# A change to a kernel

A Trainium2 kernel in raw Bass. Each change is traced through the code before it is run; then its result is given, and at the end why.

## The inputs

From the reference program:

~~~python
kernel_name = 'mk_adaln_d2_jaxref_r4_a1eb0f'
~~~

The reference program's inputs, by name, type and shape:

~~~text
L0_attn_x: float32 [8, 512, 256]
L0_attn_Wq: float32 [256, 256]
L0_attn_bq: float32 [256]
L0_attn_Wk: float32 [256, 16]
L0_attn_bk: float32 [16]
L0_attn_Wv: float32 [256, 16]
L0_attn_bv: float32 [16]
L0_attn_Wo: float32 [256, 256]
L0_attn_bo: float32 [256]
L0_ffn_Wg: float32 [256, 16]
L0_ffn_bg: float32 [16]
L0_ffn_w1: float32 [16, 256, 256]
L0_ffn_b1: float32 [16, 1]
L0_ffn_w2: float32 [16, 256, 256]
L0_ffn_b2: float32 [16, 1]
L0_ffn_w3: float32 [16, 256, 256]
L0_ffn_b3: float32 [16, 1]
L0_c: float32 [8, 256]
L0_wmod: float32 [256, 1536]
L1_attn_qkv_w: float32 [256, 768]
L1_attn_qkv_b: float32 [768]
L1_attn_out_w: float32 [256, 256]
L1_attn_out_b: float32 [256]
L1_ffn_cn_w1: float32 [256, 256]
L1_ffn_cn_b1: float32 [256]
L1_ffn_cn_w2: float32 [256, 128]
L1_ffn_cn_b2: float32 [128]
L1_ffn_cn_w3: float32 [128, 64]
L1_ffn_cn_b3: float32 [64]
L1_ffn_cn_w4: float32 [64, 1]
L1_ffn_cn_b4: float32 [1]
L1_ffn_gc_w1: float32 [256, 128]
L1_ffn_gc_b1: float32 [128]
L1_ffn_gc_w2: float32 [128, 64]
L1_ffn_gc_b2: float32 [64]
L1_ffn_gc_w3: float32 [64, 1]
L1_ffn_gc_b3: float32 [1]
L1_ffn_adaptive_range: float32 [1]
L1_c: float32 [8, 256]
L1_wmod: float32 [256, 1536]
~~~

## The kernel

This version passes the check below. Parts that the changes do not touch are left out, as marked.

~~~python
from contextlib import ExitStack
import numpy as np
import concourse.bass as bass
from concourse import mybir
F32 = mybir.dt.float32
BF16 = mybir.dt.bfloat16
U32 = mybir.dt.uint32
ALU = mybir.AluOpType
ACT = mybir.ActivationFunctionType
AX_X = mybir.AxisListType.X
P = 128
B, T, C = 8, 512, 256
NT = T // P
KC = C // P
H, HD = 16, 16
# ... lines 16 to 23 stand in the diff
def shape_constants():
    c = np.zeros((P, C_END), np.float32)
    i = np.arange(P)
# ... lines 27 to 50 left out
        self.sem, self.per = sem, per
    def done(self, q, n):
        return q.n * self.per + 2 * self.per + n
    def before(self, q, n, back=1):
        return q.n * self.per + (2 - back) * self.per + n
def settle(eng, passed):
    eng.sem_inc(passed, 1)
class Chain:
    def __init__(self, eng, signal, passed):
        self.eng, self.counter, self.passed, self.q, self.n = eng, signal, passed, None, 0
# ... lines 61 to 64 left out
    def link(self, ins):
        self.n += 1
        ins.then_inc(self.counter.sem, 1)
        self.eng.wait_ge(self.counter.sem, self.counter.done(self.q, self.n))
        settle(self.eng, self.passed)
# ... lines 70 to 72 left out
def prologue_order():
# ... lines 74 to 80 left out
    late = [("qT", i, half) for i in (2, 3) for half in range(2)]
# ... lines 82 to 92 left out
def probs_order(i):
    steps = []
# ... lines 95 to 101 left out
def attention_order():
    first = probs_order(1)
    side = probs_order(0) + first[:3]
# ... lines 105 to 111 left out
def attention_merged():
# ... lines 113 to 115 left out
    head, late = prologue_order()
# ... lines 117 to 119 left out
def index_of(order, kinds):
    steps = [s for s in order if s[0] in kinds]
    return {s: n for n, s in enumerate(steps)}, len(steps)
def setup_phase(nc, m):
    with ExitStack() as ctx:
        def sb(name, shape, dt=F32):
            return ctx.enter_context(nc.sbuf_tensor(name, shape, dt))
        def sem(name):
            return ctx.enter_context(nc.semaphore(name))
        cT = sb("cT", [P, 2, KC, B])
        wmod = sb("wmod", [P, 2, KC, 6 * C])
        eneg = sb("eneg", [P, 2, KC, B])
        silu = sb("silu", [P, 2, KC, B])
# ... lines 133 to 139 stand in the diff
        w_loaded = [sem(f"setup_wmod_loaded{n}") for n in range(2)]
        exp_done = sem("setup_exp_done")
        silu_ready = sem("silu_ready")
        rows_ready = sem("mod_rows_psum")
        cols_ready = sem("mod_cols_psum")
# ... lines 145 to 147 left out
        with nc.Block() as block:
            @block.sync
            def _(sp):
# ... lines 151 to 154 left out
                for dst, src in m.att_weights:
                    sp.dma_start(dst[:], src).then_inc(m.att_w_loaded, 16)
                sp.dma_start(m.x_in[:, 0], m.d["x"][0:NT].rearrange("i p c -> p i c")).then_inc(m.in_loaded[0], 16)
                sp.wait_ge(rows_final, 1)
                sp.dma_start(m.mod_rows, rows[:]).then_inc(stored, 16)
# ... lines 160 to 165 left out
            def _(act):
                act.wait_ge(c_loaded, 16)
                act.activation(eneg[:], cT[:], ACT.Exp, scale=-1.0).then_inc(exp_done, 1)
# ... lines 169 to 175 stand in the diff
                        last = pe.matmul(ps_row[:, place * C:(place + width) * C], silu[:, l, k, :],
                                         wmod[:, l, k, first * C:(first + width) * C], start=k == 0, stop=k == KC - 1)
                last.then_inc(rows_ready, 1)
                for l in range(2):
                    for j in range(12):
                        for k in range(KC):
                            last = pe.matmul(ps_col[:, (12 * l + j) * B:(12 * l + j + 1) * B],
                                             wmod[:, l, k, j * P:(j + 1) * P], silu[:, l, k, :],
                                             start=k == 0, stop=k == KC - 1)
                last.then_inc(cols_ready, 1)
            @block.vector
            def _(dve):
                count = [0]
                def link(ins):
                    count[0] += 1
                    ins.then_inc(chain, 1)
                    dve.wait_ge(chain, count[0])
# ... lines 193 to 205 left out
                link(dve.tensor_copy(rows[:], ps_row[:, 0:ROWS * C]))
                def scale(v):
                    link(dve.tensor_scalar(v, v, 1.0, None, ALU.add))
                def gate(v, tmp):
                    a, s = tmp
                    link(dve.scalar_tensor_tensor(out=a, in0=v, scalar=-1.0, in1=v, op0=ALU.mult, op1=ALU.max))
# ... lines 212 to 220 stand in the diff
                link(dve.tensor_copy(m.modT[:].rearrange("p l j b -> p (l j b)"), ps_col))
                cv = m.modT[:].rearrange("p l (g v k) b -> p l g v k b", g=2, v=3)
                for l in range(2):
                    scale(cv[:, l, :, 1])
                    gate(cv[:, l, :, 2], (ctmp[:, 0, l], ctmp[:, 1, l]))
ATT_ACT = ("mT", "oC", "h2T", "lg")
ATT_DVE = ("oT", "pr")
# ... lines 228 to 235 left out
        self.moments = new("att_moments", NT)
        self.cols = new("att_mod_cols", 1)
# ... lines 238 to 241 left out
        self.xn = new("att_xn_ready", NT)
# ... lines 243 to 246 left out
        self.first = new("att_first_parts_ready", NT)
# ... lines 248 to 264 left out
        self.rstd = new("att_rstd_ready", 1)
# ... lines 266 to 270 left out
def attention_phase(nc, m):
    pro, att = sum(prologue_order(), []), sum(attention_order(), [])
    merged = attention_merged()
    pa_use, _ = index_of(pro, PRO_ACT)
    aa_use, n_aa = index_of(att, ATT_ACT)
    pd_use, _ = index_of(pro, PRO_DVE)
    ad_use, _ = index_of(att, ATT_DVE)
# ... lines 278 to 280 left out
    SR, TR, PR = 2, 2, 8
# ... lines 282 to 286 left out
    with ExitStack() as ctx:
        def sb(name, shape, dt=F32):
            return ctx.enter_context(nc.sbuf_tensor(name, shape, dt))
        def sem(name):
            return ctx.enter_context(nc.semaphore(name))
        k6T, v32, mhalf = m.k6T, m.v32, m.mhalf
        wqkv, wo, wg, bqkv, bo, bg = (dst for dst, _ in m.att_weights)
        x_in, in_loaded, w_loaded = m.x_in, m.in_loaded, m.att_w_loaded
        rowb = sb("rowb", [P, 2, 3, C])
        cols = sb("cols", [P, 4])
# ... lines 297 to 299 left out
        mv = sb("mv", [P, NT, 2])
        rstd = sb("rstd", [P, NT])
        vtmp = sb("vtmp", [P, NT])
        xn = sb("xn", [P, NT, C])
        hT = sb("hT", [P, KC, T])
# ... lines 305 to 328 left out
        ps_t = m.psum[:, SR:SR + TR, :]
        ps_o = m.psum[:, 4, :]
        ps_2act = m.psum[:, 5:7, :]
        ps_dve = m.psum[:, 7, :]
        ident = m.const[:, C_IDENT:C_IDENT + P]
# ... lines 334 to 349 left out
        with nc.Block() as block:
# ... lines 351 to 378 left out
            def _(pool):
                pro_chain, att_chain = Chain(pool, g.pool_pro, m.passed), Chain(pool, g.pool_att, m.passed)
                def step(q, s):
# ... lines 382 to 390 left out
                    if s[0] == "kT":
# ... lines 392 to 396 left out
                        for i in range(NT):
                            ins = pool.tensor_tensor(x_in[:, q.s, i, :], x_in[:, q.s, i, :], gbo[:], ALU.add)
# ... lines 399 to 405 left out
                    if s[0] == "qkv":
# ... lines 407 to 413 left out
                        src = qkv[:, i, 0:C + HD].rearrange("p (h d) -> p h d", d=HD)
# ... lines 415 to 444 left out
            def _(dve):
                pro_chain, att_chain = Chain(dve, g.dve_pro, m.passed), Chain(dve, g.dve_att, m.passed)
                max_chain = Chain(dve, g.max_steps, m.passed)
                def step(q, s):
# ... lines 449 to 451 left out
                        dve.wait_ge(g.pa_drain.sem, g.pa_drain.before(q, pa_use[("hT", 1)] + 1))
# ... lines 453 to 471 left out
                    if s[0] == "sp":
# ... lines 473 to 479 left out
                        if i == NT - 1:
                            for place, part in enumerate((0, 3, 5, 0, 3, 0)):
                                ins = dve.tensor_copy(k6[:, :, place * HD:(place + 1) * HD], q6[:, :, H, part, :])
# ... lines 483 to 589 left out
                            act.wait_ge(g.ad_drain.sem, g.ad_drain.done(q, ad_use[("oT", i - 2)] + 1))
                        else:
                            act.wait_ge(g.ad_drain.sem, g.ad_drain.before(q, ad_use[("oT", i + 2)] + 1))
# ... lines 593 to 597 left out
                            act.wait_ge(g.ad_fill.sem, g.ad_fill.done(q, ad_use[("pr", i - 2)] + 1))
                        else:
                            act.wait_ge(g.ad_fill.sem, g.ad_fill.before(q, ad_use[("pr", i + 2)] + 1))
# ... lines 601 to 636 left out
                        pe.wait_ge(g.pa_drain.sem, g.pa_drain.done(q, pa_use[("hT", 1)] + 1))
# ... lines 638 to 718 left out
                        pe.wait_ge(g.ad_drain.sem, g.ad_drain.done(q, ad_use[("oT", i)] + 1))
# ... lines 720 to 748 left out
def routing_phase(nc, m):
    with ExitStack() as ctx:
        def sb(name, shape, dt=F32):
            return ctx.enter_context(nc.sbuf_tensor(name, shape, dt))
        def sem(name):
            return ctx.enter_context(nc.semaphore(name))
# ... lines 755 to 790 left out
                def link(ins):
                    count[0] += 1
                    ins.then_inc(chain, 1)
                    dve.wait_ge(chain, count[0])
# ... lines 795 to 837 left out
def expert_phase(nc, m):
    g = m.exp
    with ExitStack() as ctx:
        def sb(name, shape, dt=F32):
            return ctx.enter_context(nc.sbuf_tensor(name, shape, dt))
        def sem(name):
            return ctx.enter_context(nc.semaphore(name))
# ... lines 845 to 848 left out
        tok = sb("expert_tokens", [P, 2, 4, C])
# ... lines 850 to 857 left out
        ps_t, ps_1, ps_2 = m.psum[:, 0:2, :], m.psum[:, 2:4, :], m.psum[:, 4:6, :]
        ps_3 = m.psum[:, 6:8, :].rearrange("p b (i c) -> p (b i) c", i=2)
        rows = m.x1_d.rearrange("i p c -> (i p) c")
        tokens = m.h2_d.rearrange("i p c -> (i p) c")
        ident = m.const[:, C_IDENT:C_IDENT + P]
# ... lines 863 to 924 left out
                def turn(q, k, tiles=range(4)):
                    if k == 0 and tiles[0] == 0:
                        pe.wait_ge(gathered[q.s], q.it * 64 + 64)
                        pe.wait_ge(g.t_act.sem, g.t_act.before(q, 1))
                    if k == 1:
                        pe.wait_ge(g.t_dve.sem, g.t_dve.before(q, 1))
                    for i in tiles:
                        ins = pe.transpose(ps_t[:, k, i * P:(i + 1) * P], tok[:, q.s, i, k * P:(k + 1) * P], ident)
                        if i == 3:
                            ins.then_inc(g.t_fill.sem, 1)
# ... lines 935 to 1029 left out
        late = [[], [("PV", i - 1), ("oE", i - 1)], [("oT", i - 1)]] if i else [[]] * 3
# ... lines 1031 to 1045 left out
        self.moments = new("lin_moments", NT)
        self.cols = new("lin_mod_cols", 1)
        self.pool_steps = new("lin_pool_steps", 1 + 3 + 3)
        self.rstd = new("lin_rstd_ready", 1)
        self.xn = new("lin_xn_ready", NT)
# ... lines 1051 to 1070 left out
        self.dve_steps = new("lin_vector_steps", 2 * NT)
        self.x3_store = new("lin_x3_stored", 16 * NT)
def linear_phase(nc, m):
# ... lines 1074 to 1079 left out
    AR, SR = 2, 8
    g = m.lin
    with ExitStack() as ctx:
        def sb(name, shape, dt=F32):
            return ctx.enter_context(nc.sbuf_tensor(name, shape, dt))
        def sem(name):
            return ctx.enter_context(nc.semaphore(name))
# ... lines 1087 to 1094 left out
        x_in = sb("l_x", [P, 2, NT, C])
        rowb = sb("l_rows", [P, 2, C])
        cols = sb("l_cols", [P, 4])
# ... lines 1098 to 1100 left out
        mv = sb("l_mv", [P, NT, 2])
        rstd = sb("l_rstd", [P, NT])
        vtmp = sb("l_vtmp", [P, NT])
        xn = sb("l_xn", [P, NT, C])
        hT = sb("l_hT", [P, KC, T])
# ... lines 1106 to 1121 left out
        ps_o = m.psum[:, 3, :]
# ... lines 1123 to 1125 left out
        ident = m.const[:, C_IDENT:C_IDENT + P]
# ... lines 1127 to 1129 left out
        ready = sem("lin_constants_ready")
        in_loaded = [sem(f"lin_inputs_loaded{s}") for s in range(2)]
# ... lines 1132 to 1146 left out
        with nc.Block() as block:
# ... lines 1148 to 1163 left out
            def _(pool):
                chain = Chain(pool, g.pool_steps, m.passed)
                def step(q, s):
# ... lines 1167 to 1178 left out
                    if s == ("hT", 1):
# ... lines 1180 to 1182 left out
                        for i in range(NT):
                            ins = pool.tensor_tensor(x_in[:, q.s, i, :], x_in[:, q.s, i, :], gbo[:], ALU.add)
# ... lines 1185 to 1203 left out
            def _(dve):
                chain = Chain(dve, g.dve_steps, m.passed)
                def step(q, s):
# ... lines 1207 to 1246 left out
                    if s[0] == "oT":
# ... lines 1248 to 1251 left out
                        src = ps_dve.rearrange("p (h d) -> p h d", h=H)
# ... lines 1253 to 1276 left out
            def _(act):
                def step(q, s):
                    if s[0] == "hT":
# ... lines 1280 to 1283 left out
                        act.activation(hT[:, k, :], ps_act, ACT.Identity, bias=cols[:, k:k + 1],
                                       scale=cols[:, KC + k:KC + k + 1]).then_inc(g.pa_drain.sem, 1)
                    if s[0] == "qk":
# ... lines 1287 to 1289 left out
                        act.activation(rt[:, n % 2, :], ps_qk[:, n % 2, :], ACT.Relu, bias=bneg[:, n:n + 1],
                                       scale=-1.0).then_inc(g.qk_relu.sem, 1)
# ... lines 1292 to 1302 left out
                            act.wait_ge(g.ad_drain.sem, g.ad_drain.done(q, ad_use[("oT", i - 2)] + 1))
                        else:
                            act.wait_ge(g.ad_drain.sem, g.ad_drain.before(q, ad_use[("oT", i + 2)] + 1))
# ... lines 1306 to 1310 left out
                            act.wait_ge(g.ad_fill.sem, g.ad_fill.done(q, ad_use[("pr", i - 2)] + 1))
                        else:
                            act.wait_ge(g.ad_fill.sem, g.ad_fill.before(q, ad_use[("pr", i + 2)] + 1))
                        act.activation(oNT[:, i % 2].rearrange("p k t -> p (k t)"), ps_act[:, 0:KC * P],
                                       ACT.Copy).then_inc(g.aa_drain.sem, 1)
                act.wait_ge(ready, 2)
                program(act, step)
            @block.tensor
            def _(pe):
# ... lines 1320 to 1328 left out
                def step(q, s):
                    if s[0] == "hT":
                        k = s[1]
                        pe.wait_ge(g.xn.sem, g.xn.done(q, NT))
# ... lines 1333 to 1364 left out
                    if s[0] == "A":
# ... lines 1366 to 1370 left out
                        at, t = 32 * r, slice(i * P, (i + 1) * P)
# ... lines 1372 to 1410 left out
                    if s[0] == "oC":
                        i = s[1]
                        pe.wait_ge(g.ad_drain.sem, g.ad_drain.done(q, ad_use[("oT", i)] + 1))
# ... lines 1414 to 1426 left out
                pe.wait_ge(ready, 2)
                program(pe, step, enter)
CYCLES = 3
def coupling_projections(q):
# ... lines 1431 to 1460 stand in the diff
    with ExitStack() as ctx:
        def sb(name, shape, dt=F32):
            return ctx.enter_context(nc.sbuf_tensor(name, shape, dt))
        def sem(name):
            return ctx.enter_context(nc.semaphore(name))
        w1 = sb("c_w1", [P, 2, KC, C])
# ... lines 1467 to 1470 left out
        g1w = sb("c_g1", [P, KC, P])
        g2w = sb("c_g2", [P, 64])
        g3w = sb("c_g3", [64, P])
        bias = sb("c_bias", [P, 9])
# ... lines 1475 to 1493 stand in the diff
        gs3 = sb("c_gs3", [P, 2])
        coef = sb("c_coef", [P, 2, 2])
        pr = sb("c_projected", [P, 2, 2, 2, KC, T])
        a1 = sb("c_a1", [P, 2, 2, KC, T])
        a2 = sb("c_a2", [P, 2, T])
        a3 = sb("c_a3", [P, T])
        th = sb("c_th", [P, 2, T])
        cc = sb("c_cc", [P, 2, T])
        pre = sb("c_pre", [P, 2, KC, T])
        tmp = sb("c_tmp", [P, KC, T])
        tht = sb("c_th_tokens", [P, CYCLES, NT, 2])
        ct = sb("c_cc_tokens", [P, CYCLES, NT, 2])
        al2 = sb("c_alpha2", [P, NT, 2])
        be2 = sb("c_beta2", [P, NT, 2])
# ... lines 1508 to 1520 stand in the diff
        ready = sem("cpl_constants_ready")
        in_loaded = [sem(f"cpl_inputs_loaded{s}") for s in range(3)]
        stats = sem("cpl_stats")
        moments = sem("cpl_moments")
        pool_steps = sem("cpl_pool_steps")
        rstd_ready = sem("cpl_rstd_ready")
        cols_ready = sem("cpl_mod_cols")
        xn_ready = sem("cpl_xn_ready")
        x_fill = sem("cpl_turned_filled")
        x_drain = sem("cpl_turned_drained")
# ... lines 1531 to 1537 left out
        l3 = sem("cpl_layer3_ready")
        l4_fill = sem("cpl_layer4_filled")
        l4 = sem("cpl_layer4_ready")
        tok_fill = sem("cpl_tokens_filled")
# ... lines 1542 to 1550 stand in the diff
                for s in order:
                    if s[0] == "ln":
                        q = s[1]
# ... lines 1554 to 1574 stand in the diff
                def link(ins):
                    count[0] += 1
                    ins.then_inc(pool_steps, 1)
                    pool.wait_ge(pool_steps, count[0])
                    settle(pool, m.passed)
                def step(s):
                    if s[0] == "st":
                        q = s[1]
# ... lines 1583 to 1621 stand in the diff
                    step(s)
            @block.vector
            def _(dve):
                count = [0]
                def signed(ins):
                    count[0] += 1
                    ins.then_inc(dve_steps, 1)
                    return count[0]
                def link(ins):
                    dve.wait_ge(dve_steps, signed(ins))
# ... lines 1632 to 1658 stand in the diff
                        dve.tensor_scalar(coef[:, q % 2, :], gs3[:], half[:, 3:4], 0.1, ALU.mult, ALU.add).then_inc(coef_ready, 1)
                    if s[0] == "up":
# ... lines 1661 to 1664 left out
                        link(dve.tensor_scalar(cc[:, a, :], th[:, a, :], half[:, 2:3], coef[:, q % 2, a:a + 1], ALU.mult, ALU.add))
                        dst = tmp[:] if c else pre[:, a]
                        if c == 0:
                            dve.wait_ge(pr_drain, pr_use[("PR", q, a, 1, 1)] + 1)
                        steps = [signed(dve.tensor_tensor(dst[:, k, :], pr[:, q % 2, a, 1, k, :], cc[:, a, :], ALU.mult))
                                 for k in range(KC)]
                        for k in range(KC):
                            dve.wait_ge(dve_steps, steps[k])
                            base = pre[:, a, k, :] if c else pr[:, q % 2, a, 0, k, :]
                            dve.tensor_tensor(pre[:, a, k, :], base, dst[:, k, :], ALU.add).then_inc(pre_ready, 1)
# ... lines 1675 to 1679 left out
                    if s[0] == "fin":
                        q = s[1]
                        dve.wait_ge(tok, CYCLES * (q + 1))
                        for a in range(2):
                            ins = dve.tensor_scalar(ct[:, :, :, a], tht[:, :, :, a], half[:, 2:3], coef[:, q % 2, a:a + 1],
                                                    ALU.mult, ALU.add)
                        link(ins)
                        dve.tensor_tensor(prod[:, 0], ct[:, 0], ct[:, 1], ALU.mult)
                        link(dve.tensor_tensor(be2[:], ct[:, 0], ct[:, 1], ALU.add))
                        dve.tensor_scalar(al2[:], prod[:, 0], -1.0, 1.0, ALU.mult, ALU.add)
# ... lines 1690 to 1714 stand in the diff
                dve.tensor_scalar(w1[:, 1, 0, :], w1[:, 0, 1, :], nsgn[:, 0:1], None, ALU.mult)
                dve.tensor_scalar(w1[:, 1, 1, :], w1[:, 0, 0, :], sgn, None, ALU.mult)
                dve.tensor_scalar(half[:, 0:1], bias[:, 4:5], 0.5, None, ALU.mult)
                dve.tensor_scalar(half[:, 1:2], bias[:, 7:8], 0.5, None, ALU.mult)
                dve.tensor_scalar(half[:, 2:3], bias[:, 8:9], 0.3, None, ALU.mult)
                dve.tensor_scalar(half[:, 3:4], bias[:, 8:9], 0.7, None, ALU.mult).then_inc(ready, 1)
                dve.wait_ge(ready, 2)
                for s in order:
                    step(s)
# ... lines 1724 to 1739 stand in the diff
                            act.activation(gs2[:], src[0:64], ACT.Gelu, bias=bias[0:64, 6:7]).then_inc(x_drain, 1)
                        if n == 3:
                            if q:
                                act.wait_ge(coef_ready, q)
                            act.activation(gs3[:], src, ACT.Tanh, bias=half[:, 1:2], scale=0.5).then_inc(x_drain, 1)
                    if s[0] == "PR":
                        _, q, a, w, h = s
                        act.wait_ge(pr_fill, pr_use[s] + 1)
                        src = ps_1[:, pr_use[s] % 2]
                        if w == 0:
                            act.activation(a1[:, q % 2, a, h, :], src, ACT.Gelu, bias=bias[:, h:h + 1])
                        act.activation(pr[:, q % 2, a, w, h, :], src, ACT.Copy).then_inc(pr_drain, 1)
                    if s[0] == "L2":
                        _, q, c, a = s
                        act.wait_ge(l2_fill, l2_use[s] + 1)
                        act.activation(a2[:, a, :], ps_2[:, a, :], ACT.Gelu, bias=bias[:, 2:3]).then_inc(l2, 1)
                    if s[0] == "L3":
                        _, q, c = s
                        act.wait_ge(l3_fill, CYCLES * q + c + 1)
                        act.activation(a3[:], ps_3, ACT.Gelu, bias=bias[:, 3:4]).then_inc(l3, 1)
                    if s[0] == "L4":
                        _, q, c = s
                        for a in range(2):
                            act.wait_ge(l4_fill, 4 * q + 2 * c + a + 1)
                            act.activation(th[:, a, :], ps_2[:, a, :], ACT.Tanh, bias=half[:, 0:1], scale=0.5).then_inc(l4, 1)
                    if s[0] == "tok":
# ... lines 1766 to 1772 stand in the diff
                        _, q, c, a = s
                        for k in range(KC):
                            act.wait_ge(pre_ready, 8 * q + 4 * c + 2 * a + k + 1)
                            act.activation(a1[:, q % 2, a, k, :], pre[:, a, k, :], ACT.Gelu, bias=bias[:, k:k + 1]).then_inc(l1, 1)
                act.wait_ge(ready, 2)
                for s in order:
                    step(s)
            @block.tensor
            def _(pe):
# ... lines 1782 to 1805 stand in the diff
                        n = pr_use[s]
                        pe.wait_ge(x_drain, x_use[("hT", q, a, 1)] + 1)
# ... lines 1808 to 1814 stand in the diff
                        _, q, c, a = s
                        if c:
                            pe.wait_ge(l4, 4 * q + 2 * (c - 1) + a + 1)
                        elif q:
                            pe.wait_ge(l2, l2_use[("L2", q - 1, CYCLES - 1, a)] + 1)
                        for k in range(KC):
                            if c:
                                pe.wait_ge(l1, 8 * q + 4 * (c - 1) + 2 * a + k + 1)
                            else:
                                pe.wait_ge(pr_drain, pr_use[("PR", q, a, 0, k)] + 1)
                            last = pe.matmul(ps_2[:, a, :], w2[:, k, :], a1[:, q % 2, a, k, :], start=k == 0, stop=k == KC - 1)
                        last.then_inc(l2_fill, 1)
# ... lines 1827 to 1833 stand in the diff
                                             tile_position=(0, 64 * a))
                        last.then_inc(l3_fill, 1)
                    if s[0] == "L4":
                        _, q, c = s
                        pe.wait_ge(l3, CYCLES * q + c + 1)
                        for a in range(2):
                            pe.matmul(ps_2[:, a, :], w4[64 * a:64 * a + 64, :], a3[64 * a:64 * a + 64, :], start=True, stop=True,
                                      tile_position=(64 * a, 0)).then_inc(l4_fill, 1)
# ... lines 1842 to 1852 stand in the diff
INPUTS = {
    "const": (P, C_END), "x": (B * NT, P, C), "cT": (P, 2, KC, B), "wmod": (P, 2, KC, 6 * C),
# ... lines 1855 to 1862 left out
def build(nc, d, out):
    m = Shared()
    m.d, m.primed = d, []
    with ExitStack() as ctx:
# ... lines 1867 to 1870 left out
        def sb(name, shape, dt=F32):
            return ctx.enter_context(nc.sbuf_tensor(name, shape, dt))
        def dram(name, shape):
            return nc.dram_tensor(name, shape, F32, kind="Internal").ap()
        m.passed = ctx.enter_context(nc.semaphore("waits_passed"))
# ... lines 1876 to 1878 left out
        m.out_t = out.rearrange("b (i p) c -> (b i) p c", p=P)
# ... lines 1880 to 1883 left out
        m.modT = sb("modT", [P, 2, 12, B])
        m.psum = ctx.enter_context(nc.psum_tensor("psum", [P, 8, 512], F32))
        m.mod_rows = dram("mod_rows", (B, ROWS * C))
# ... lines 1887 to 1890 left out
        with ExitStack() as inner:
# ... lines 1892 to 1894 left out
            m.x_in = inner.enter_context(nc.sbuf_tensor("x_in", [P, 2, NT, C], F32))
            m.in_loaded = [inner.enter_context(nc.semaphore(f"att_inputs_loaded{s}")) for s in range(2)]
            m.att_w_loaded = inner.enter_context(nc.semaphore("att_weights_loaded"))
# ... lines 1898 to 1912 left out
def pack(i):
    def rows(v, n=P):
# ... lines 1915 to 1955 left out
~~~

## The check

Each version is built for the chip and then run in the instruction-level simulator with its race detector on. The run must end, and the outputs must be finite and agree with the reference within bounds. A version can fail by a data race, a semaphore race, a deadlock, NaN or inf, wrong values, a read of memory that it has not written, or a refusal by the build. The simulator fills memory that was never written with NaN and refuses most reads of bytes that still belong to an earlier tile.

## Change 1, to the kernel above

~~~diff
--- before.py
+++ after.py
@@ -16,8 +16,7 @@
 E, TOPK = 16, 64
 EPS = 1e-5
 NEG = -1e30
-ROWS, ROW_GATE_A, ROW_SHIFT_B, ROW_SCALE_B, ROW_GATE_B, ROW_GATE_L1 = 8, 0, 1, 2, 3, 4
-ROW_SHIFT_C, ROW_SCALE_C, ROW_GATE_C = 5, 6, 7
+ROWS, ROW_GATE_A, ROW_SHIFT_B, ROW_SCALE_B, ROW_GATE_B, ROW_GATE_L1 = 5, 0, 1, 2, 3, 4
 HG = 4
 C_IDENT, C_NEGS, C_NEGT, C_KEEP, C_BD, C_SEQ, C_SGN, C_PARITY, C_ROPE = 0, 128, 256, 384, 512, 768, 769, 770, 772
 C_END = C_ROPE + NT * 2 * HD
@@ -133,7 +132,7 @@
         rows = sb("rows", [B, ROWS * C])
         rtmp = sb("rtmp", [B, 2, C])
         ctmp = sb("ctmp", [P, 2, 2, 2, KC, B])
-        ps_row = m.psum[0:B, 0:4, :].rearrange("b n f -> b (n f)")
+        ps_row = m.psum[0:B, 0:3, :].rearrange("b n f -> b (n f)")
         ps_col = m.psum[:, 6, 0:2 * 12 * B]
         loaded = sem("setup_loaded")
         c_loaded = sem("setup_c_loaded")
@@ -169,7 +168,7 @@
             @block.tensor
             def _(pe):
                 pe.wait_ge(silu_ready, 1)
-                for l, first, place, width in ((0, 2, 0, 2), (0, 4, 2, 2), (1, 2, 4, 2), (1, 4, 6, 2)):
+                for l, first, place, width in ((0, 2, 0, 2), (0, 4, 2, 2), (1, 2, 4, 1)):
                     if first == 2:
                         pe.wait_ge(w_loaded[l], 16)
                     for k in range(KC):
@@ -212,9 +211,8 @@
                     link(dve.tensor_scalar(a, a, 0.25, None, ALU.max))
                     link(dve.tensor_scalar(s, v, 0.0, 2.0, ALU.is_ge, ALU.mult))
                     link(dve.scalar_tensor_tensor(out=v, in0=s, scalar=-1.0, in1=a, op0=ALU.add, op1=ALU.mult))
-                for n in (ROW_SCALE_B, ROW_SCALE_C):
-                    scale(rows[:, n * C:(n + 1) * C])
-                for n in (ROW_GATE_A, ROW_GATE_B, ROW_GATE_L1, ROW_GATE_C):
+                scale(rows[:, ROW_SCALE_B * C:(ROW_SCALE_B + 1) * C])
+                for n in (ROW_GATE_A, ROW_GATE_B, ROW_GATE_L1):
                     gate(rows[:, n * C:(n + 1) * C], (rtmp[:, 0], rtmp[:, 1]))
                 dve.sem_inc(rows_final, 1)
                 dve.wait_ge(cols_ready, 1)
@@ -1431,30 +1429,33 @@
     return [("PR", q, a, w, h) for a in range(2) for w in range(2) for h in range(KC)]
 def coupling_order():
     turn = lambda q: [("hT", q, a, k) for a in range(2) for k in range(KC)]
-    order = [("ln", 0), ("ln", 1), ("ln", 2), ("st", 0), ("xn", 0, 0), ("xn", 0, 1)] + turn(0)
-    order += [("g", 0, 1), ("PR", 0, 0, 0, 0), ("PR", 0, 0, 0, 1), ("g", 0, 2), ("PR", 0, 1, 0, 0), ("PR", 0, 1, 0, 1),
-              ("g", 0, 3), ("st", 1)]
+    order = [("ln", 0), ("ln", 1), ("ln", 2), ("st", 0), ("xn", 0)] + turn(0)
+    order += [("g", 0, 1)] + [("PR", 0, 0, 0, h) for h in range(KC)] + [("g", 0, 2), ("diag", 0)]
+    order += [("PR", 0, 1, 0, h) for h in range(KC)] + [("g", 0, 3), ("st", 1)]
     late = [("PR", 0, a, 1, h) for a in range(2) for h in range(KC)]
     pairs = B // 2
     for q in range(pairs):
-        nxt = q + 1 < pairs
-        fill = turn(q + 1) + [("g", q + 1, n) for n in (1, 2, 3)] if nxt else []
-        pr = coupling_projections(q + 1) if nxt else []
-        side = late + [s for s in fill if s[0] == "hT"]
-        order += [("x0", q, 0), ("x0", q, 1)] + ([("xn", q + 1, 0), ("xn", q + 1, 1)] if nxt else [])
-        order += [("L2", q, 0, 0), ("L2", q, 0, 1)] + side[:2] + [("L3", q, 0)] + side[2:4] + [("L4", q, 0), ("tok", q, 0)]
-        order += side[4:] + [("up", q, 0, 0), ("up", q, 0, 1), ("r2", q, 0), ("r2", q, 1)]
-        order += [s for s in fill if s[0] == "g"][:1] + pr[:2] + [("L2", q, 1, 0)] + pr[2:3] + [("L2", q, 1, 1)]
-        order += [s for s in fill if s[0] == "g"][1:2] + pr[3:4] + [("L3", q, 1)] + pr[4:5]
-        order += [s for s in fill if s[0] == "g"][2:] + [("L4", q, 1), ("tok", q, 1)] + pr[5:7]
-        order += [("up", q, 1, 0), ("up", q, 1, 1)] + ([("st", q + 2)] if q + 2 < pairs else [])
-        order += [("L2", q, 2, 0), ("L2", q, 2, 1)] + pr[7:] + [("L3", q, 2), ("tok", q, 2), ("fin", q)]
-        order += [("ln", q + 3)] if q + 3 < pairs else []
+        n = q + 1
+        nxt = n < pairs
+        pr = coupling_projections(n) if nxt else []
+        turns = turn(n) if nxt else []
+        glob = [("g", n, i) for i in (1, 2, 3)] if nxt else []
+        out = [("oT", q - 1, i) for i in range(2 * NT)] if q else []
+        fill = late + out
+        order += ([("xn", n)] if nxt else [])
+        order += [("L2", q, 0, 0), ("L2", q, 0, 1)] + fill[:1] + [("L3", q, 0)] + fill[1:2] + [("L4", q, 0), ("tok", q, 0)]
+        order += fill[2:4] + turns + [("up", q, 0, 0), ("up", q, 0, 1)] + [("diag", n)] * nxt
+        order += pr[:1] + [("L2", q, 1, 0)] + fill[4:5] + pr[1:2] + fill[5:6] + glob[:1] + [("r2", q, 0), ("L2", q, 1, 1)]
+        order += pr[2:3] + fill[6:7] + [("L3", q, 1), ("r2", q, 1)] + glob[1:2] + pr[3:4] + [("L4", q, 1), ("tok", q, 1)] + fill[7:]
+        order += [("up", q, 1, 0), ("up", q, 1, 1)] + glob[2:] + pr[4:5] + [("ln", q + 2)] * (q >= 1 and q + 2 < pairs)
+        order += pr[5:6] + [("L2", q, 2, 0)] + pr[6:7] + [("st", q + 2)] * (q + 2 < pairs)
+        order += [("L2", q, 2, 1)] + pr[7:] + [("L3", q, 2), ("tok", q, 2), ("fin", q)]
         late = []
-    return order
+    return order + [("oT", pairs - 1, i) for i in range(2 * NT)]
 def coupling_phase(nc, m):
     order = coupling_order()
     x_use, _ = index_of(order, ("hT", "g"))
+    o_use, _ = index_of(order, ("oT",))
     pr_use, _ = index_of(order, ("PR",))
     l2_use, _ = index_of(order, ("L2",))
     R = B // 2
@@ -1475,19 +1476,18 @@
         half = sb("c_half", [P, 4])
         mhalf = sb("c_mhalf", [P, 2 * NT])
         nsgn = sb("c_nsgn", [P, 1])
-        turn_sign = sb("c_turn_sign", [P, C])
         x_in = sb("c_x", [P, 3, 2 * NT, C])
-        rowb = sb("c_rows", [P, 3, 2, 3, C])
-        gsign = sb("c_gate_signed", [P, 2, C])
-        mul = sb("c_row_scale", [P, 2, 2, C])
-        add = sb("c_row_shift", [P, 2, 2, C])
-        cols = sb("c_cols", [P, 4, 2])
+        cols = sb("c_cols", [P, 6, 2])
+        sgate = sb("c_gate_signed", [P, KC, 2])
+        nbias = sb("c_nbias", [P, 2 * NT])
+        diag = sb("c_gate_diag", [P, 2, 2, 2 * KC, P])
+        ot = sb("c_out", [P, 2, 2 * NT, C])
         bst = sb("c_bst", [P, 2 * NT, 6])
         mv = sb("c_mv", [P, 2 * NT, 2])
         rstd = sb("c_rstd", [P, 2 * NT])
         vtmp = sb("c_vtmp", [P, 2 * NT])
-        xn = sb("c_xn", [P, 2, 2 * NT, C])
-        o = sb("c_x0T", [P, 2, KC, T])
+        xn = sb("c_xn", [P, 2 * NT, C])
+        o = sb("c_x0T", [P, 2, 2, KC, T])
         sums = sb("c_sums", [P, KC, 2])
         gs1 = sb("c_gs1", [P, 2])
         gs2 = sb("c_gs2", [64, 2])
@@ -1508,13 +1508,12 @@
         al3 = sb("c_alpha3", [P, NT, 2])
         be3 = sb("c_beta3", [P, NT, 2])
         prod = sb("c_products", [P, 3, NT, 2])
-        x0 = sb("c_x0_gated", [P, 2, NT, C])
-        tx0 = sb("c_turned_gated", [P, 2, NT, C])
         ps_1 = m.psum[:, 0:2, :]
         ps_2 = m.psum[:, 2:4, :]
         ps_3 = m.psum[:, 4, :]
-        ps_x = m.psum[:, 5:7, :]
-        ps_t = m.psum[:, 7, 0:2 * NT]
+        ps_x = m.psum[:, 5, :]
+        ps_o = m.psum[:, 6:8, :]
+        ps_t = m.psum[:, 4, 0:2 * NT]
         ident = m.const[:, C_IDENT:C_IDENT + P]
         sgn = m.const[:, C_SGN:C_SGN + 1]
         w_loaded = sem("cpl_weights_loaded")
@@ -1542,9 +1541,12 @@
         tok = sem("cpl_tokens_ready")
         dve_steps = sem("cpl_vector_steps")
         pre_ready = sem("cpl_next_layer1_ready")
-        x0_ready = sem("cpl_gated_inputs_ready")
+        nbias_ready = sem("cpl_nbias_ready")
+        diag_ready = sem("cpl_gate_diag_ready")
+        o_fill = sem("cpl_output_turned")
+        fin = sem("cpl_token_coefficients")
         done = sem("cpl_output_ready")
-        store = sem("cpl_output_stored")
+        store = [sem(f"cpl_output_stored{s}") for s in range(2)]
         with nc.Block() as block:
             @block.sync
             def _(sp):
@@ -1554,21 +1556,18 @@
                         if q >= 3:
                             sp.wait_ge(done, 2 * NT * (q - 2))
                         sp.dma_start(x_in[:, q % 3], m.x3_d[q * 2 * NT:(q + 1) * 2 * NT].rearrange("i p c -> p i c")).then_inc(in_loaded[q % 3], 16)
-                        for a in range(2):
-                            sp.dma_start(rowb[:, q % 3, a].rearrange("p r c -> p (r c)"),
-                                         m.mod_rows[2 * q + a:2 * q + a + 1, ROW_SHIFT_C * C:(ROW_GATE_C + 1) * C].to_broadcast([P, 3 * C])).then_inc(in_loaded[q % 3], 16)
                         if q == 0:
                             for dst, src in ((w1[:, 0], m.d["c1"]), (w2[:], m.d["c2"]), (w3[:], m.d["c3"]), (w4[0:64], m.d["c4"]),
                                              (w4[64:P], m.d["c4"]), (g1w[:], m.d["g1"]), (g2w[:], m.d["g2"]), (g3w[:], m.d["g3"]),
                                              (bias[:], m.d["cb"])):
                                 sp.dma_start(dst, src).then_inc(w_loaded, 16)
-                    if s[0] == "fin":
-                        q = s[1]
-                        for n in range(NT):
-                            sp.wait_ge(done, 2 * NT * q + 2 * n + 2)
-                            sp.dma_start(m.out_t[q * 2 * NT + 2 * n:q * 2 * NT + 2 * n + 2].rearrange("i p c -> p i c"),
-                                         x0[:].rearrange("p a i c -> p (a i) c")[:, 2 * n:2 * n + 2]).then_inc(store, 16)
-                sp.wait_ge(store, 16 * NT * R)
+                    if s[0] == "oT" and s[2] % 2:
+                        _, q, n = s
+                        sp.wait_ge(done, 2 * NT * q + n + 1)
+                        sp.dma_start(m.out_t[q * 2 * NT + n - 1:q * 2 * NT + n + 1].rearrange("i p c -> p i c"),
+                                     ot[:, q % 2, n - 1:n + 1]).then_inc(store[q % 2], 16)
+                for s in range(2):
+                    sp.wait_ge(store[s], 16 * NT * (R // 2))
             @block.gpsimd
             def _(pool):
                 count = [0]
@@ -1583,39 +1582,10 @@
                         pool.wait_ge(moments, 2 * NT * (q + 1))
                         settle(pool, m.passed)
                         if q:
-                            pool.wait_ge(xn_ready, 2 * NT * q)
+                            pool.wait_ge(xn_ready, q)
                             settle(pool, m.passed)
                         link(pool.tensor_scalar(vtmp[:], mv[:, :, 1], EPS, None, ALU.add))
                         pool.tensor_tensor(rstd[:], vtmp[:], mhalf[:], ALU.pow).then_inc(rstd_ready, 1)
-                    if s[0] == "x0":
-                        _, q, a = s
-                        shift, scale, gate = (rowb[:, q % 3, a, n, :] for n in range(3))
-                        if a == 0:
-                            pool.wait_ge(in_loaded[q % 3], q // 3 * 48 + 48)
-                            settle(pool, m.passed)
-                        pool.tensor_tensor(mul[:, a, 0, :], scale, gate, ALU.mult)
-                        pool.tensor_tensor(add[:, a, 0, :], shift, gate, ALU.mult)
-                        link(pool.tensor_tensor(gsign[:, a, :], gate, turn_sign[:], ALU.mult))
-                        for h in range(KC):
-                            here, other = slice(h * P, (h + 1) * P), slice((1 - h) * P, (2 - h) * P)
-                            pool.tensor_tensor(mul[:, a, 1, here], scale[:, other], gsign[:, a, here], ALU.mult)
-                            ins = pool.tensor_tensor(add[:, a, 1, here], shift[:, other], gsign[:, a, here], ALU.mult)
-                        link(ins)
-                        pool.wait_ge(xn_ready, 2 * NT * q + NT * (a + 1))
-                        settle(pool, m.passed)
-                        if q:
-                            pool.wait_ge(store, 16 * NT * q)
-                            settle(pool, m.passed)
-                        src = xn[:, q % 2, a * NT:(a + 1) * NT, :]
-                        pool.tensor_tensor(x0[:, a], src, mul[:, a, 0, :].unsqueeze(1).to_broadcast([P, NT, C]), ALU.mult)
-                        for h in range(KC):
-                            here, other = slice(h * P, (h + 1) * P), slice((1 - h) * P, (2 - h) * P)
-                            ins = pool.tensor_tensor(tx0[:, a, :, here], src[:, :, other],
-                                                     mul[:, a, 1, here].unsqueeze(1).to_broadcast([P, NT, P]), ALU.mult)
-                        link(ins)
-                        pool.tensor_tensor(x0[:, a], x0[:, a], add[:, a, 0, :].unsqueeze(1).to_broadcast([P, NT, C]), ALU.add)
-                        pool.tensor_tensor(tx0[:, a], tx0[:, a], add[:, a, 1, :].unsqueeze(1).to_broadcast([P, NT, C]),
-                                           ALU.add).then_inc(x0_ready, 1)
                 pool.wait_ge(ready, 1)
                 settle(pool, m.passed)
                 for s in order:
@@ -1632,27 +1602,25 @@
                 def step(s):
                     if s[0] == "st":
                         q = s[1]
-                        dve.wait_ge(in_loaded[q % 3], q // 3 * 48 + 48)
-                        if q:
-                            dve.wait_ge(x_drain, x_use[("hT", q - 1, 1, 1)] + 1)
-                        dve.tensor_copy(cols[:], m.modT[:, 1, 6:10, 2 * q:2 * q + 2]).then_inc(cols_ready, 1)
+                        dve.wait_ge(in_loaded[q % 3], q // 3 * 16 + 16)
                         for i in range(2 * NT):
                             dve.bn_stats(bst[:, i, :], x_in[:, q % 3, i, :]).then_inc(stats, 1)
                         dve.wait_ge(stats, 2 * NT * (q + 1))
                         if q:
-                            dve.wait_ge(xn_ready, 2 * NT * q)
+                            dve.wait_ge(xn_ready, q)
                         settle(dve, m.passed)
                         for i in range(2 * NT):
                             dve.bn_aggr(mv[:, i, :], bst[:, i, :]).then_inc(moments, 1)
-                    if s[0] == "xn":
-                        _, q, a = s
+                        if q:
+                            dve.wait_ge(diag_ready, q)
+                        dve.tensor_copy(cols[:], m.modT[:, 1, 6:12, 2 * q:2 * q + 2])
+                        dve.tensor_scalar(sgate[:, 0, :], m.modT[:, 1, 10, 2 * q:2 * q + 2], sgn, None, ALU.mult)
+                        dve.tensor_scalar(sgate[:, 1, :], m.modT[:, 1, 11, 2 * q:2 * q + 2], nsgn[:, 0:1], None,
+                                          ALU.mult).then_inc(cols_ready, 1)
+                        dve.wait_ge(moments, 2 * NT * (q + 1))
                         dve.wait_ge(rstd_ready, q + 1)
-                        if q >= 2:
-                            dve.wait_ge(x0_ready, 2 * (q - 1))
-                            dve.wait_ge(x_fill, x_use[("hT", q - 2, 1, 1)] + 1)
-                        for i in range(a * NT, (a + 1) * NT):
-                            dve.tensor_scalar(xn[:, q % 2, i, :], x_in[:, q % 3, i, :], mv[:, i, 0:1], rstd[:, i:i + 1],
-                                              ALU.subtract, ALU.mult).then_inc(xn_ready, 1)
+                        dve.scalar_tensor_tensor(out=nbias[:], in0=mv[:, :, 0], scalar=-1.0, in1=rstd[:], op0=ALU.mult,
+                                                 op1=ALU.mult).then_inc(nbias_ready, 1)
                     if s[0] == "g" and s[2] == 3:
                         q = s[1]
                         dve.wait_ge(x_drain, x_use[s] + 1)
@@ -1690,25 +1658,22 @@
                         link(dve.tensor_tensor(prod[:, 1], ct[:, 2], be2[:], ALU.mult))
                         dve.tensor_tensor(al3[:], al2[:], prod[:, 1], ALU.subtract)
                         link(dve.tensor_tensor(prod[:, 2], ct[:, 2], al2[:], ALU.mult))
-                        link(dve.tensor_tensor(be3[:], be2[:], prod[:, 2], ALU.add))
-                        dve.wait_ge(x0_ready, 2 * (q + 1))
-                        steps = []
-                        for n in range(2 * NT):
-                            a, i = n // NT, n % NT
-                            steps.append(signed(dve.scalar_tensor_tensor(
-                                out=x0[:, a, i, :], in0=x0[:, a, i, :], scalar=al3[:, i, a:a + 1], in1=x_in[:, q % 3, n, :],
-                                op0=ALU.mult, op1=ALU.add)))
-                        for n in range(2 * NT):
-                            a, i = n // NT, n % NT
-                            dve.wait_ge(dve_steps, steps[n])
-                            dve.scalar_tensor_tensor(out=x0[:, a, i, :], in0=tx0[:, a, i, :], scalar=be3[:, i, a:a + 1],
-                                                     in1=x0[:, a, i, :], op0=ALU.mult, op1=ALU.add).then_inc(done, 1)
+                        dve.tensor_tensor(be3[:], be2[:], prod[:, 2], ALU.add).then_inc(fin, 1)
+                        dve.wait_ge(fin, q + 1)
+                    if s[0] == "oT":
+                        _, q, n = s
+                        a, i = n // NT, n % NT
+                        dve.wait_ge(o_fill, o_use[s] + 1)
+                        if q >= 2:
+                            dve.wait_ge(store[q % 2], 16 * NT * (q // 2))
+                        link(dve.scalar_tensor_tensor(out=ot[:, q % 2, n, :], in0=ps_o[:, n % 2, 0:C], scalar=al3[:, i, a:a + 1],
+                                                      in1=x_in[:, q % 3, n, :], op0=ALU.mult, op1=ALU.add))
+                        dve.scalar_tensor_tensor(out=ot[:, q % 2, n, :], in0=ps_o[:, n % 2, C:2 * C], scalar=be3[:, i, a:a + 1],
+                                                 in1=ot[:, q % 2, n, :], op0=ALU.mult, op1=ALU.add).then_inc(done, 1)
                 dve.memset(mhalf[:], -0.5)
                 dve.memset(w4pair[:], 0.0)
-                dve.memset(turn_sign[:], -1.0)
-                link(dve.tensor_scalar(nsgn[:], sgn, -1.0, None, ALU.mult))
-                dve.memset(turn_sign[:, 0:64], 1.0)
-                dve.memset(turn_sign[:, 192:256], 1.0).then_inc(ready, 1)
+                dve.tensor_scalar(nsgn[:], sgn, -1.0, None, ALU.mult).then_inc(ready, 1)
+                dve.wait_ge(ready, 1)
                 dve.wait_ge(w_loaded, 9 * 16)
                 for a in range(2):
                     dve.tensor_copy(w4pair[64 * a:64 * a + 64, a:a + 1], w4[64 * a:64 * a + 64, 0:1])
@@ -1724,16 +1689,38 @@
             @block.scalar
             def _(act):
                 def step(s):
+                    if s[0] == "xn":
+                        q = s[1]
+                        act.wait_ge(nbias_ready, q + 1)
+                        act.wait_ge(in_loaded[q % 3], q // 3 * 16 + 16)
+                        if q:
+                            act.wait_ge(x_fill, x_use[("hT", q - 1, 1, 1)] + 1)
+                        for i in range(2 * NT):
+                            ins = act.activation(xn[:, i, :], x_in[:, q % 3, i, :], ACT.Identity, bias=nbias[:, i:i + 1],
+                                                 scale=rstd[:, i:i + 1])
+                        ins.then_inc(xn_ready, 1)
+                    if s[0] == "diag":
+                        q = s[1]
+                        act.wait_ge(cols_ready, q + 1)
+                        if q >= 2:
+                            act.wait_ge(o_fill, 2 * NT * (q - 1))
+                        for a in range(2):
+                            for k in range(KC):
+                                act.activation(diag[:, q % 2, a, k, :], ident, ACT.Copy, scale=cols[:, 4 + k, a:a + 1])
+                                ins = act.activation(diag[:, q % 2, a, KC + k, :], ident, ACT.Copy, scale=sgate[:, k, a:a + 1])
+                        ins.then_inc(diag_ready, 1)
                     if s[0] == "hT":
                         _, q, a, k = s
                         act.wait_ge(x_fill, x_use[s] + 1)
                         act.wait_ge(cols_ready, q + 1)
-                        act.activation(o[:, a, k, :], ps_x[:, x_use[s] % 2], ACT.Identity, bias=cols[:, k, a:a + 1],
+                        if q >= 2:
+                            act.wait_ge(o_fill, 2 * NT * (q - 1))
+                        act.activation(o[:, q % 2, a, k, :], ps_x, ACT.Identity, bias=cols[:, k, a:a + 1],
                                        scale=cols[:, KC + k, a:a + 1], accum_out=sums[:, k, a:a + 1]).then_inc(x_drain, 1)
                     if s[0] == "g":
                         _, q, n = s
                         act.wait_ge(x_fill, x_use[s] + 1)
-                        src = ps_x[:, x_use[s] % 2, 0:2]
+                        src = ps_x[:, 0:2]
                         if n == 1:
                             act.activation(gs1[:], src, ACT.Gelu, bias=bias[:, 5:6], scale=1.0 / T).then_inc(x_drain, 1)
                         if n == 2:
@@ -1766,7 +1753,7 @@
                         _, q, c = s
                         act.wait_ge(tok_fill, CYCLES * q + c + 1)
                         if q:
-                            act.wait_ge(done, 2 * NT * q)
+                            act.wait_ge(fin, q)
                         act.activation(tht[:, c].rearrange("p i a -> p (i a)"), ps_t, ACT.Tanh, bias=half[:, 0:1],
                                        scale=0.5).then_inc(tok, 1)
                     if s[0] == "up":
@@ -1782,24 +1769,22 @@
                 def step(s):
                     if s in x_use:
                         n = x_use[s]
-                        at = ps_x[:, n % 2]
-                        if n >= 2:
-                            pe.wait_ge(x_drain, n - 1)
+                        if n:
+                            pe.wait_ge(x_drain, n)
                     if s[0] == "hT":
                         _, q, a, k = s
-                        pe.wait_ge(xn_ready, 2 * NT * q + NT * (a + 1))
+                        pe.wait_ge(xn_ready, q + 1)
                         for i in range(NT):
-                            last = pe.transpose(at[:, i * P:(i + 1) * P], xn[:, q % 2, a * NT + i, k * P:(k + 1) * P], ident)
+                            last = pe.transpose(ps_x[:, i * P:(i + 1) * P], xn[:, a * NT + i, k * P:(k + 1) * P], ident)
                         last.then_inc(x_fill, 1)
                     if s[0] == "g":
-                        pe.wait_ge(x_drain, n)
                         if s[2] == 1:
                             for k in range(KC):
-                                last = pe.matmul(at[:, 0:2], g1w[:, k, :], sums[:, k, :], start=k == 0, stop=k == KC - 1)
+                                last = pe.matmul(ps_x[:, 0:2], g1w[:, k, :], sums[:, k, :], start=k == 0, stop=k == KC - 1)
                         if s[2] == 2:
-                            last = pe.matmul(at[0:64, 0:2], g2w[:], gs1[:], start=True, stop=True)
+                            last = pe.matmul(ps_x[0:64, 0:2], g2w[:], gs1[:], start=True, stop=True)
                         if s[2] == 3:
-                            last = pe.matmul(at[:, 0:2], g3w[:], gs2[:], start=True, stop=True)
+                            last = pe.matmul(ps_x[:, 0:2], g3w[:], gs2[:], start=True, stop=True)
                         last.then_inc(x_fill, 1)
                     if s[0] == "PR":
                         _, q, a, w, h = s
@@ -1808,7 +1793,7 @@
                         if n >= 2:
                             pe.wait_ge(pr_drain, n - 1)
                         for k in range(KC):
-                            last = pe.matmul(ps_1[:, n % 2, :], w1[:, w, k, h * P:(h + 1) * P], o[:, a, k, :],
+                            last = pe.matmul(ps_1[:, n % 2, :], w1[:, w, k, h * P:(h + 1) * P], o[:, q % 2, a, k, :],
                                              start=k == 0, stop=k == KC - 1)
                         last.then_inc(pr_fill, 1)
                     if s[0] == "L2":
@@ -1827,7 +1812,7 @@
                     if s[0] == "L3":
                         _, q, c = s
                         if q or c:
-                            pe.wait_ge(l3, CYCLES * q + c)
+                            pe.wait_ge(tok, CYCLES * q + c)
                         for a in range(2):
                             pe.wait_ge(l2, l2_use[("L2", q, c, a)] + 1)
                             last = pe.matmul(ps_3[64 * a:64 * a + 64, :], w3[:], a2[:, a, :], start=True, stop=True,
@@ -1842,11 +1827,21 @@
                     if s[0] == "tok":
                         _, q, c = s
                         pe.wait_ge(l3, CYCLES * q + c + 1)
-                        if q or c:
-                            pe.wait_ge(tok, CYCLES * q + c)
                         for i in range(NT):
                             last = pe.matmul(ps_t[:, 2 * i:2 * i + 2], a3[:, i * P:(i + 1) * P], w4pair[:], start=True, stop=True)
                         last.then_inc(tok_fill, 1)
+                    if s[0] == "oT":
+                        _, q, n = s
+                        a, i = n // NT, n % NT
+                        pe.wait_ge(diag_ready, q + 1)
+                        if o_use[s] >= 2:
+                            pe.wait_ge(done, o_use[s] - 1)
+                        for w in range(2):
+                            for k in range(KC):
+                                last = pe.matmul(ps_o[:, n % 2, (KC * w + k) * P:(KC * w + k + 1) * P],
+                                                 o[:, q % 2, a, 1 - k if w else k, i * P:(i + 1) * P], diag[:, q % 2, a, KC * w + k, :],
+                                                 start=True, stop=True)
+                        last.then_inc(o_fill, 1)
                 pe.wait_ge(ready, 2)
                 for s in order:
                     step(s)
~~~

### Trace

1. The diff, hunk by hunk.
- ROWS goes from 8 to 5. `ps_row` covers banks 0 to 2. The setup matmuls use places 0, 2 and 4. One `scale` and three `gate` calls remain.
- `coupling_order` is rewritten. It has new steps `("xn", q)`, `("diag", q)` and `("oT", q, n)`, and `x0` is gone.
- Buffers: `rowb`, `mul`, `add`, `gsign`, `turn_sign`, `x0` and `tx0` go. `sgate`, `nbias`, `diag` and `ot` come. `o` gets two slots and `xn` one.
- PSUM: `ps_x` is bank 5, `ps_o` banks 6 and 7, `ps_t` shares bank 4 with `ps_3`.
- Semaphores: `nbias_ready`, `diag_ready`, `o_fill`, `fin`, and `store` as a pair.
- Sync: one input DMA per pair, and stores at odd `oT` steps.
- Pool: the `x0` block goes.
- Vector: `st` gains cols, sgate and nbias; `oT` is added; `ready` signalling changes.
- Scalar: `xn` and `diag` are added; `hT` gains a wait on `o_fill`; `tok` waits on `fin`.
- Tensor: `ps_x` is single-buffered, L3 waits on `tok`, `oT` is added.

2. Rows. Places 0 and 2 with width 2 give columns 0:512 and 512:1024; place 4 with width 1 gives 1024:1280. Each fits one bank, and 5*256 = 1280 columns are copied. The order is gate A, shift B, scale B, gate B, gate L1, matching the constants. Closed.

3. Space. Removed per partition: rowb 18 KiB, gsign 2, mul 4, add 4, turn_sign 1, half of xn 8, x0 8, tx0 8. Added: o 8, diag 8, ot 16, plus small ones. The total falls.

4. Values. `cols` copies `modT[:, 1, 6:12]`: shift 0 and 1, scale 2 and 3, gate 4 and 5, read as `cols[:, k]`, `cols[:, KC + k]` and `cols[:, 4 + k]`. The setup loop already scales and gates modT for both layers. In `oT`, w=0 gives chunk k times its gate; w=1 gives chunk 1-k times `sgate[k]`. The old turn sign is + on 0:64 and 192:256, and `w1[:, 1, 1]` uses sgn while `w1[:, 1, 0]` uses nsgn, which agrees with sgate. `nbias` is -mean*rstd. The arithmetic agrees.

5. Is `cols` overwritten while ScalarE reads it? `st` q waits `dve.wait_ge(diag_ready, q)`, and `diag` q-1 follows every `hT` q-1 on ScalarE. The Trainium skill's PSUM page says that queue is strict FIFO. `st` 1 needs `diag_ready` 1; `("diag", 0)` stands before `("st", 1)` and needs only `cols_ready` 1 from `st` 0. No cycle there.

6. Bank 4 sharing. `tok` matmuls wait `l3` at CYCLES*q+c+1, so the layer-3 output has been drained. The next L3 waits `tok` at CYCLES*q+c, so `ps_t` has been read. Closed.

7. Inputs. There is one DMA per pair, so the threshold `q // 3 * 16 + 16` fits. `("ln", 3)` comes in trip q=1 and needs `done` 8, which all eight `oT` steps of pair 0 give. It follows `fill[7:]`, so its place in the order is sound.

8. The two-slot `o`: can ScalarE overwrite it safely, and can its new wait be met? ScalarE runs `if q >= 2: act.wait_ge(o_fill, 2 * NT * (q - 1))` before writing `o[:, q % 2, a, k, :]`. With NT = 512/128 = 4, `hT` of pair 2 needs `o_fill` >= 8. The only increment is `last.then_inc(o_fill, 1)`, one per `oT` on TensorE. Eight therefore means all of `("oT", 0, 0)` to `("oT", 0, 7)` on TensorE.

9. The order by trips, with pairs = 4.
- Trip q=0: `late` has four PR steps and `out` is empty, so `fill` has four items. `turns` is pair 1, which does not wait on `o_fill`. Then `late = []`.
- Trip q=1: `out` is `oT` of pair 0, n = 0 to 7, so `fill` is those eight. The lines place `fill[:1]` (n=0), then L3, `fill[1:2]` (n=1), then L4 and tok. Next comes `fill[2:4] + turns`, which is n=2 and 3 followed by `hT` 2,0,0; 2,0,1; 2,1,0; 2,1,1. Only later come `fill[4:5]`, `fill[5:6]`, `fill[6:7]` and `fill[7:]`, that is n=4 to 7.

10. TensorE against ScalarE at that point. Both run `for s in order: step(s)`.
- TensorE passes `oT` 0 to 3 once Vector drains their banks, so `o_fill` = 4.
- TensorE does `hT` 2,0,0 and raises `x_fill`. Pair 0 and pair 1 each use seven `x_use` entries, so this entry is index 14.
- At `hT` 2,0,1 (index 15), `if n: pe.wait_ge(x_drain, n)` needs `x_drain` 15, so entry 14 must be drained.
- ScalarE at `hT` 2,0,0 has its `x_fill` and `cols_ready`, then waits for `o_fill` 8. It holds 4.
- ScalarE raises `x_drain` only with the activation behind that wait, so `x_drain` stays at 14.
- TensorE cannot reach `("oT", 0, 4)`, which stands behind all four `hT` of pair 2 in its stream.

Neither engine can move.

11. Does anything break the cycle? The drains of `ps_x` are ScalarE's alone, and the printed `hT` branches are complete on both engines. `o_fill` has no other increment. Vector at `("oT", 0, 4)` waits `o_fill` 5 and stops as well. The old two-bank `ps_x` would not have helped either: its second bank lets one more `hT` through, not four.

12. Could an earlier fault come first? Before trip 1's turns the new accesses are xn 0 and 1, diag 0 and 1, and `oT` 0 to 3. `xn` 1 waits for the transposes of pair 0 through `x_fill`. `oT` index 2 waits `done` 1, which frees its bank. `al3` and `be3` are waited for through `fin`. The first two pairs write `o`, `diag` and `ot` in fresh slots. `nsgn` is waited for through `ready` 1. No race was found on the way.

13. Weighing. The cycle of steps 8 to 10 holds on every schedule, since it follows from program order and fixed counts. The forecast is a hang in the coupling phase, at pair 2's turned input, with ScalarE waiting for `o_fill` 8 and TensorE for `x_drain` 15.

Verdict before the run: it deadlocks (chance of passing: 3 in 100).

### Result

The version deadlocked.

~~~text
DeadlockException: Deadlock detected!
simulate(): machine quiescent with 13 timeline(s) still parked — deadlock:
  Core 0: PE waits for ACT, ACT waits for PE.
  The program has branches, so an instruction said to be still to come may never run.
  Core 0: PE is stuck at I-12180 (EventSemaphore, just before kernel.py:1778): cpl_turned_drained (Sem226) is 14 and must be >= 15. ACT I-11685 (Activation, kernel.py:1718) would add 1, but ACT is stuck at it; 13 more instructions would add to it.
  Core 0: ACT is stuck at I-11685 (Activation, kernel.py:1718): cpl_output_turned (Sem243) is 4 and must be >= 8. PE I-12211 (Matmult, kernel.py:1841) would add 1, but comes 25 instr
~~~

## Trying a fix

Steps 8 to 10 found it: the message's ACT waits for `cpl_output_turned` 8 at 4, PE for `cpl_turned_drained` 15 at 14. `("diag", 2)` has the same slip: it needs `o_fill` 8 before `fill[4:]`. Placing `fill[2:]` before `turns` serves both.

~~~diff
--- before.py
+++ after.py
@@ -1445,7 +1445,7 @@
         order += ([("xn", n)] if nxt else [])
         order += [("L2", q, 0, 0), ("L2", q, 0, 1)] + fill[:1] + [("L3", q, 0)] + fill[1:2] + [("L4", q, 0), ("tok", q, 0)]
-        order += fill[2:4] + turns + [("up", q, 0, 0), ("up", q, 0, 1)] + [("diag", n)] * nxt
-        order += pr[:1] + [("L2", q, 1, 0)] + fill[4:5] + pr[1:2] + fill[5:6] + glob[:1] + [("r2", q, 0), ("L2", q, 1, 1)]
-        order += pr[2:3] + fill[6:7] + [("L3", q, 1), ("r2", q, 1)] + glob[1:2] + pr[3:4] + [("L4", q, 1), ("tok", q, 1)] + fill[7:]
+        order += fill[2:] + turns + [("up", q, 0, 0), ("up", q, 0, 1)] + [("diag", n)] * nxt
+        order += pr[:1] + [("L2", q, 1, 0)] + pr[1:2] + glob[:1] + [("r2", q, 0), ("L2", q, 1, 1)]
+        order += pr[2:3] + [("L3", q, 1), ("r2", q, 1)] + glob[1:2] + pr[3:4] + [("L4", q, 1), ("tok", q, 1)]
         order += [("up", q, 1, 0), ("up", q, 1, 1)] + glob[2:] + pr[4:5] + [("ln", q + 2)] * (q >= 1 and q + 2 < pairs)
         order += pr[5:6] + [("L2", q, 2, 0)] + pr[6:7] + [("st", q + 2)] * (q + 2 < pairs)
~~~

All eight `oT` of pair q-1 now stand before `hT` and `diag` of pair q+1, so each `o_fill` threshold is met by earlier steps. Trip 0 keeps its order, since its `fill` has four items. No buffer or count changes, and `ln` 3 still follows `done` 8. The remaining risk is a race or a late wait in pairs 2 and 3, or in the left-out `r2` lines, which the hang hid. The printed waits all point backward, so a pass is likely. Chance of passing: 86 in 100.

The patched version passed the check.

The run confirms that `fill[2:]` before `turns` clears both waits at `hT` and `diag`; it was not run on a chip. The patch cures the fault and keeps the two-slot `o` and `diag`. It gives up the placing of `oT` 4 to 7 among the `PR`, `L2` and `L3` steps, also in trip 3, where `turns` is empty and nothing required it. Another place to mend is the slot count of `o` and `diag`.

## Why change 1 failed

With every engine walking one order, a wait is safe where the increments it counts belong to steps that stand before it and whose own waits can be met. An increment from a later step can meet it only if the producer reaches that step without anything that stands behind the wait on the waiting engine. Here TensorE cannot reach `("oT", 0, 4)` without the `x_drain` increment behind ScalarE's wait. This follows from the code's program order and counts. The earlier kernel had one `o`, read only by `PR`, whose steps on TensorE precede the next pair's transposes; the `x_fill` wait of `hT` therefore protected the overwrite. The change added `oT` as a later reader. The debugging page of the Trainium skill lists unsatisfiable semaphore waits as a cause of hangs, so a chip would hang too (not run).

The trace in hindsight. The forecast was right. Steps 8 to 10 decided it. The trace did not follow the same wait in `diag` 2, which clearing `hT` alone would have exposed. Step 12 is false in part: "the new accesses are xn 0 and 1, diag 0 and 1, and `oT` 0 to 3" omits `xn` 2, which trip 1 issues first and without which `hT` 2,0,0 could not be transposed, and `st` 2, issued in trip 0. The race search was therefore incomplete, though the printed waits cover `xn` 2: `x_fill` through `x_use[("hT", q - 1, 1, 1)] + 1`. Step 11's claim about where Vector stops passes through `up`, partly left out. Step 1's "`st` gains cols" is also false: the old `st` already copied `m.modT[:, 1, 6:10, 2 * q:2 * q + 2]` into `cols`, and the change moves and widens that copy. The first result shows no race reported before the hang; the patched version's pass shows none in the later pairs either, in its own order.

To carry over. When a change adds a wait, or reorders steps that several in-order engines share, count how many increments the producer can reach without anything that stands behind the wait on the waiting engine, and compare with the threshold. Increments of steps that stand before the wait are the first to count; a later one counts only if the producer can run ahead to it.
